# A change to a kernel

A Trainium2 kernel in raw Bass for eight cores. Each change is traced through the code before it is run; then its result is given, and at the end why.

## The inputs

From the reference program:

~~~python
kernel_name = 'mk_hybrid_d1_jaxref_r8_c9af60'
~~~

The reference program's inputs, by name, type and shape, before any split over the cores:

~~~text
L0_attn_a_hidden_states: float32 [8, 256, 128]
L0_attn_a_in_proj_w: float32 [512, 128]
L0_attn_a_conv_w: float32 [256, 1, 4]
L0_attn_a_conv_b: float32 [256]
L0_attn_a_A_log: float32 [4]
L0_attn_a_dt_w: float32 [4, 256]
L0_attn_a_dt_b: float32 [4]
L0_attn_a_B_w: float32 [256, 256]
L0_attn_a_C_w: float32 [256, 256]
L0_attn_a_D: float32 [4]
L0_attn_a_ln_w: float32 [256]
L0_attn_a_ln_b: float32 [256]
L0_attn_a_out_proj_w: float32 [128, 256]
L0_attn_b_W_DQ: float32 [64, 8]
L0_attn_b_W_UQ: float32 [8, 64]
L0_attn_b_W_DKV: float32 [128, 8]
L0_attn_b_W_UKV: float32 [16, 128]
L0_attn_b_W_QR: float32 [64, 8]
L0_attn_b_W_KR: float32 [64, 8]
L0_attn_b_W_O: float32 [8, 8]
L0_attn_b_q_norm_w: float32 [8]
L0_attn_b_k_norm_w: float32 [8]
L0_ffn_shared_w1: float32 [512, 128]
L0_ffn_shared_w2: float32 [128, 512]
L0_ffn_experts_w1: float32 [8, 512, 128]
L0_ffn_experts_w2: float32 [8, 128, 512]
L0_ffn_gate_w: float32 [8, 128]
~~~

## The kernel

This version passes the check below. Parts that the changes do not touch are left out, as marked.

~~~python
from contextlib import ExitStack
import numpy as np
import concourse.bass as bass
from concourse import mybir
F32 = mybir.dt.float32
F32R = mybir.dt.float32r
BF16 = mybir.dt.bfloat16
U32 = mybir.dt.uint32
I32 = mybir.dt.int32
ALU = mybir.AluOpType
ACT = mybir.ActivationFunctionType
AX = mybir.AxisListType
CORES = 8
P = 128
LN_EPS = 1e-5
RMS_EPS = 1.1920929e-07
MASKED = -1e30
def hybrid_kernel(nc, x, front_w, mamba_w, moe_w, latent_w, low_w, w_o_t, out):
    C, D = x.shape[1], x.shape[2]
    T = C * P
# ... lines 21 to 26 stand in the diff
    H = 16
    HD = D // H
    HG = 4
    NG = H // HG
    TILES = NG * C
    NSEC = 4
# ... lines 33 to 37 left out
    assert C == 2 and D == P and HALF == T and NE == 8
    with ExitStack() as ctx:
        def sb(name, shape, dt=F32, stack=ctx):
            return stack.enter_context(nc.sbuf_tensor(name, shape, dt))
        def sem(name):
            return ctx.enter_context(nc.semaphore(name))
        PS = ctx.enter_context(nc.psum_tensor("PS", [P, 8, 512], F32))
        X = sb("X", [P, C, D])
        ident = sb("ident", [P, 2 * P])
# ... lines 47 to 49 left out
        xn = sb("xn", [P, C, D])
# ... lines 51 to 62 left out
        latent_s = sb("latent_s", [P, 3 * HD])
        low_s = sb("low_s", [64, 4 * HD])
        w_o_s = sb("w_o_s", [HD, HD])
# ... lines 66 to 70 left out
        conv_w_s = field(front_s, KI * TAPS).rearrange("p (k t) -> p k t", k=KI)
        conv_b_s = field(front_s, KI)
        skip_s = field(front_s, KI)
        at[0] = 0
        dt_w_s = field(mamba_s, KI * NH).rearrange("p (k h) -> p k h", k=KI)
        bc_s = field(mamba_s, 2 * KI * DI)
        w_out_s = field(mamba_s, KI * D).rearrange("p (k n) -> p k n", k=KI)
        gate_w_s = field(mamba_s, NE)
        a_log_s, dt_b_s = (field(mamba_s, NH) for _ in range(2))
        ln_ws_s, ln_bs_s = (field(mamba_s, KI) for _ in range(2))
        qn_s, kn_s = (field(mamba_s, HD) for _ in range(2))
        small = sb("small", [HD, NSEC * HD])
        av = sb("av", [HD, HD])
        rep8 = sb("rep8", [HD, H, HD])
        wa_rep = sb("wa_rep", [P, NSEC * HD])
        w_all = sb("w_all", [P, NSEC, HG, HD])
# ... lines 87 to 105 left out
        mamba = ExitStack()
        raw = sb("raw", [P, 1 + NE, 2, HID], stack=mamba)
        xn_t = sb("xn_t", [P, TAPS - 1 + T], stack=mamba)
        w_tap = sb("w_tap", [P, TAPS, P], stack=mamba)
        conv_o = sb("conv_o", [P, T], stack=mamba)
        xs_t = sb("xs_t", [P, KI, T], stack=mamba)
# ... lines 112 to 122 stand in the diff
        dec = sb("dec", [P, NH, DEC], stack=mamba)
        mix = sb("mix", [P, NH, DEC], stack=mamba)
        yst = sb("yst", [P, C, 6], stack=mamba)
        ymv = sb("ymv", [P, C, 2], stack=mamba)
        ylg = sb("ylg", [P, C], stack=mamba)
        yrs = sb("yrs", [P, C], stack=mamba)
        gated = sb("gated", [P, C, DI], stack=mamba)
        g_t = sb("g_t", [P, C, DI], stack=mamba)
        mamba.close()
# ... lines 132 to 151 left out
        s_x = sem("s_x"); s_front = sem("s_front"); s_mw = sem("s_mw"); s_aw = sem("s_aw"); s_out = sem("s_out")
        s_raw = [sem(f"s_raw{k}") for k in range(1 + NE)]
        s_hi_a = sem("s_hi_a"); s_w_lo = sem("s_w_lo")
        s_const = sem("s_const"); s_ident = sem("s_ident"); s_rep = sem("s_rep"); s_head_in = sem("s_head_in")
        s_mv = sem("s_mv"); s_ln_lg = sem("s_ln_lg"); s_rs = sem("s_rs"); s_xn = sem("s_xn")
        s_stats = sem("s_stats"); s_x1 = sem("s_x1")
        s_zero = sem("s_zero"); s_xn_ps = sem("s_xn_ps"); s_xnt_a = sem("s_xnt_a"); s_xnt_d = sem("s_xnt_d")
        s_xc_ps = sem("s_xc_ps"); s_z_ps = sem("s_z_ps");
# ... lines 160 to 168 stand in the diff
        s_ob_ps = sem("s_ob_ps"); s_gated = sem("s_gated"); s_gt_ps = sem("s_gt_ps"); s_gt = sem("s_gt"); s_gt_d = sem("s_gt_d"); s_o_ps = sem("s_o_ps")
        s_ss = sem("s_ss"); s_sslg = sem("s_sslg"); s_rr = sem("s_rr")
        def pair(name):
            return [sem(f"{name}{m}") for m in range(2)]
        m_xt_ps = sem("m_xt_ps"); m_xh = pair("m_xh"); m_xl = sem("m_xl"); m_xt = pair("m_xt")
        m_lg_ps = sem("m_lg_ps"); m_lg = pair("m_lg"); m_gap = pair("m_gap"); m_th = pair("m_th")
        m_gates = pair("m_gates"); m_gates_ps = sem("m_gates_ps"); m_gates_t = pair("m_gates_t")
# ... lines 176 to 178 left out
        s_aw_ps = sem("s_aw_ps"); s_small = sem("s_small"); s_qrow = sem("s_qrow"); s_small2 = sem("s_small2")
        s_wrep = sem("s_wrep"); s_wall = sem("s_wall"); s_rowk = sem("s_rowk"); s_pads = sem("s_pads")
        s_xa_ps = sem("s_xa_ps"); s_xat = sem("s_xat"); s_qkvm_ps = sem("s_qkvm_ps"); s_sq = sem("s_sq"); s_kw = sem("s_kw")
        s_v = sem("s_v"); s_k2 = sem("s_k2"); s_q1 = sem("s_q1"); s_qhi = sem("s_qhi")
        s_qlo = sem("s_qlo"); s_khi = sem("s_khi"); s_klo = sem("s_klo"); s_kt_ps = sem("s_kt_ps"); s_qt_ps = sem("s_qt_ps")
        s_qt = sem("s_qt"); s_kz_a = sem("s_kz_a"); s_kz_d = sem("s_kz_d"); s_kt = sem("s_kt"); s_kz_p = sem("s_kz_p")
        s_seen = sem("s_seen"); s_m_ps = sem("s_m_ps"); s_max = sem("s_max")
        s_nm = sem("s_nm"); s_q2_ps = sem("s_q2_ps"); s_q2 = sem("s_q2"); s_e_ps = sem("s_e_ps"); s_exp = sem("s_exp")
        s_pv = sem("s_pv"); s_ot = sem("s_ot"); s_ot_d = sem("s_ot_d");
        s_ox = sem("s_ox"); s_or = sem("s_or"); s_div = sem("s_div")
        block = ctx.enter_context(nc.Block())
        EARLY = 4
        def rows(c):
            return slice(c * P, (c + 1) * P)
# ... lines 193 to 198 left out
        def chunks(n):
            return [slice(0, 2 * T)] if n < UNITS - 1 else [slice(0, T), slice(T, 2 * T)]
        def whole(n, cols):
            return PS[:, n % RING, cols] if n < UNITS - 1 else h_last[:, cols]
# ... lines 203 to 211 stand in the diff
        picked = picks[:, 32:32 + C * NE].rearrange("p (c e) -> p c e", c=C)
        ln_rs = [PS[:, 3 - c, 511:512] for c in range(C)]
        turned = PS[:, 6:6 + C, 0:P]
        def projected(bank, n):
            return PS[:, bank:bank + n, :].rearrange("p i (c n) -> p (i c) n", c=C)[:, :, 0:NSEC * HG * HD]
# ... lines 217 to 223 left out
        def wide(t, b, n):
            return part(t, b).rearrange("p t j e -> p (t j) e").unsqueeze(2).broadcast_to((P, TILES // 2 * HG, n, HD))
        @block.sync
        def _(sp):
            sp.dma_start(X[0:P // 2, :, :], x[0:P // 2]).then_inc(s_x, 16)
            sp.dma_start(front_s[0:P // 2, :], front_w[0:P // 2]).then_inc(s_front, 16)
            for dst, src in ((latent_s, latent_w), (low_s, low_w), (w_o_s, w_o_t)):
                sp.dma_start(dst[:, :], src).then_inc(s_aw, 16)
            sp.dma_start(mamba_s[:, :], mamba_w).then_inc(s_mw, 16)
            for k in range(1 + NE):
                sp.dma_start(raw[:, k, :, :], moe_w[k]).then_inc(s_raw[k], 16)
            for m in range(2):
# ... lines 236 to 238 left out
                for i, (e0, e1) in enumerate(((0, 2), (2, NE))):
                    sp.dma_start(gates_b[:, e0:e1, :].rearrange("p e t -> p (e t)"),
                                 gates_d[m][C * e0:C * e1, :].rearrange("(o j) p -> o (j p)", o=1)
                                 .broadcast_to((P, (e1 - e0) * T))).then_inc(m_gb[i][m], 16)
            sp.wait_ge(m_res[1], 1)
            sp.dma_start(out[:, 0, :], X[:, 0, :]).then_inc(s_out, 16)
            sp.wait_ge(s_out, 16 * C)
        @block.gpsimd
        def _(pool):
            def take_low(k, part):
                pool.wait_ge(s_hi_a, 2 * k + part + 1)
                pool.tensor_tensor(w_lo[:, k, part, :], raw[:, k, part, :], w_hi[:, k, part, :].bitcast(F32),
                                   ALU.subtract).then_inc(s_w_lo, 1)
            def constants():
                pool.memset(ident[:, :], 0.0).then_inc(s_const, 1)
                pool.wait_ge(s_const, 1)
                pool.affine_select(out=ident[:, 0:P], in_=ident[:, 0:P], compare_op=ALU.not_equal, fill=1.0,
# ... lines 256 to 258 left out
                pool.tensor_copy(rep8[:, :, :], ident[0:HD, 0:HD].unsqueeze(1).broadcast_to((HD, H, HD))).then_inc(s_rep, 1)
# ... lines 260 to 266 left out
                pool.tensor_tensor(head_in[:, :], head_of[:, 0:2 * HG], head_of[:, 2 * HG:H], ALU.add).then_inc(s_head_in, 1)
                pool.wait_ge(s_head_in, 1)
                pool.tensor_tensor(head_in[:, 0:HG], head_in[:, 0:HG], head_in[:, HG:2 * HG], ALU.add).then_inc(s_head_in, 1)
            def masks():
# ... lines 271 to 276 left out
                pool.affine_select(out=mask_st[:, :, :], in_=mask_st[:, :, :], compare_op=ALU.is_ge, fill=MASKED,
                                   base=0, pattern=[[0, 4], [1, P]], channel_multiplier=-1).then_inc(s_const, 1)
                pool.tensor_copy(ident_b[:, :], ident[:, 0:P]).then_inc(s_const, 1)
            def mamba_weights():
# ... lines 281 to 294 stand in the diff
                pool.tensor_tensor(w_all[:, :, :, :], wa_rep[:, :].rearrange("p (s e) -> p s e", s=NSEC).unsqueeze(2)
                                   .broadcast_to((P, NSEC, HG, HD)),
                                   head_in[:, 0:HG].unsqueeze(1).unsqueeze(3).broadcast_to((P, NSEC, HG, HD)),
                                   ALU.mult).then_inc(s_wall, 1)
# ... lines 299 to 313 left out
            def hide_future(g):
                pairs = [[0, HG], [1, P]]
                for c, at_ in enumerate((0, T)):
                    pool.wait_ge(s_exp, 2 * g + c + 1)
                    pool.affine_select(out=probs[:, g % 3, :, at_:at_ + P], in_=probs[:, g % 3, :, at_:at_ + P],
# ... lines 319 to 332 stand in the diff
            late_keys()
            pool.wait_ge(s_kz_p, HG)
            for g in range(NG - 1):
                hide_future(g)
        @block.scalar
        def _(act):
# ... lines 339 to 346 left out
            def round_high(k, part):
                act.wait_ge(s_raw[k], 16)
                act.copy(w_hi[:, k, part, :], raw[:, k, part, :]).then_inc(s_hi_a, 1)
            def mamba_act():
                act.dma_start(X[P // 2:P, :, :], x[P // 2:P]).then_inc(s_x, 16)
# ... lines 352 to 355 left out
                act.copy(xn_t[:, TAPS - 1:TAPS - 1 + P], PS[:, 0, 0:P]).then_inc(s_xnt_a, 1)
# ... lines 357 to 359 left out
                act.activation(xs_t[:, 0, :], PS[:, 2, 0:T], ACT.Silu, bias=conv_b_s[:, 0:1]).then_inc(s_xs, 1)
                act.wait_ge(s_tap, TAPS)
                act.activation(xs_t[:, 1, :], conv_o[:, :], ACT.Silu).then_inc(s_xs, 1)
# ... lines 363 to 365 left out
                act.wait_ge(s_nabs, 1)
                act.activation(u[:, :, :], nabs[:, :, :], ACT.Exp).then_inc(s_u, 1)
                act.wait_ge(s_u, 1)
                act.activation(lg[:, :, :], u[:, :, :], ACT.Ln, bias=1.0).then_inc(s_lg, 1)
                act.wait_ge(s_mw, 16)
                act.activation(ea[:, :], a_log_s, ACT.Exp).then_inc(s_ea, 1)
                act.wait_ge(s_la, 1)
# ... lines 373 to 382 stand in the diff
                    act.copy(c_t[:, k, :], PS[:, (1, 7)[k], 0:T]).then_inc(s_ct, 1)
                for k in range(1, EARLY):
                    for part in range(2):
                        round_high(k, part)
                def turned_gate(c):
                    act.wait_ge(s_zt_ps, c + 1)
                    act.copy(z_t[:, c, :], PS[:, 5 + c, 0:DI]).then_inc(s_zt, 1)
                turned_gate(0)
                act.wait_ge(s_gt_ps, 1)
                act.copy(g_t[:, 0, :], PS[:, 2, 0:DI]).then_inc(s_gt, 1)
                turned_gate(1)
                act.wait_ge(s_ymv, C)
# ... lines 395 to 407 stand in the diff
                    ln_root(3)
                    act.preload_act_table(ACT.Silu)
                def hidden(n):
                    act.wait_ge(m_up[m], n + 1)
                    if n >= RING:
                        act.wait_ge(m_lo[m], n - RING + 1)
                        act.wait_ge(m_down[m], n - RING + 1)
# ... lines 415 to 420 stand in the diff
                hidden(1)
                act.wait_ge(m_gap[m], 1)
                act.activation(th[:, :], gap[:, :], ACT.Tanh, scale=0.5).then_inc(m_th[m], 1)
# ... lines 424 to 427 left out
            def attn_act():
                both_logs()
                ln_root(2)
                for c in range(C):
                    act.wait_ge(s_xa_ps, c + 1)
                    act.copy(xa_t[:, rows(c)], turned[:, c, :]).then_inc(s_xat, 1)
# ... lines 434 to 443 left out
                def key_high(b):
                    act.wait_ge(s_k2, b + 1)
                    act.copy(slots(k_pad, b, 0, 2).bitcast(F32R), wide(k2, b, 2)).then_inc(s_khi, 1)
                def query_high(b):
                    act.wait_ge(s_q1, b + 1)
                    act.copy(slots(q_pad, b, 0, 3)[:, :, 0:3:2, :].bitcast(F32R), wide(q1, b, 2)).then_inc(s_qhi, 1)
                def value_columns(b):
                    act.wait_ge(s_k2, b + 1)
                    act.copy(part(v_pad, b)[:, :, :, 0:HD], section(b, 2)).then_inc(s_v, 1)
                def turned_keys(g):
                    act.wait_ge(s_kt_ps, 1)
                    for j in range(HG // 2):
                        lanes = slice(SLOT * j, SLOT * (j + 1))
                        act.copy(k_z[lanes, g, j, :], PS[lanes, 4, g * T:(g + 1) * T]).then_inc(s_kz_a, 1)
                def turned_queries(g):
                    act.wait_ge(s_qt_ps, 1)
                    act.copy(q_t[:, 0, g, :], PS[:, 7, g * T:(g + 1) * T]).then_inc(s_qt, 1)
                def queries_out(g):
                    act.wait_ge(s_q2_ps, g + 1)
                    act.copy(q_t[:, 1, g, :], PS[:, 3, 0:T]).then_inc(s_q2, 1)
                def values_out(g):
                    act.wait_ge(s_pv, g + 1)
                    act.copy(o_t[:, g, :], PS[:, o_bank(g), 0:T]).then_inc(s_ot, 1)
# ... lines 467 to 484 left out
                act.copy(k_t[:, :, :], PS[:, 5, :].rearrange("p (g t) -> p g t", g=2)).then_inc(s_kt, 1)
                act.wait_ge(s_qt_ps, 2)
                act.copy(q_t[:, 0, 2:NG, :], PS[:, 3, :].rearrange("p (g t) -> p g t", g=2)).then_inc(s_qt, 1)
                act.wait_ge(s_kt, 1)
                for j in range(HG):
                    lanes = slice(SLOT * j, SLOT * (j + 1))
                    act.copy(k_z[lanes, 2, j, :], k_t[lanes, 0, :]).then_inc(s_kz_a, 1)
# ... lines 492 to 511 left out
            act.dma_start(out[:, 1, :], X[:, 1, :]).then_inc(s_out, 16)
        @block.tensor
        def _(pe):
            eye = ident[:, 0:P]
            def keep_clock(n, bank):
                for _ in range(n):
                    pe.matmul(PS[:, bank, :], still[:, 0:P], still[:, :], start=True, stop=True)
            def mamba_pe():
                pe.wait_ge(s_ident, 1)
                for c in range(C):
                    pe.wait_ge(s_xn, c + 1)
                    pe.transpose(PS[:, c, 0:P], xn[:, c, :], eye).then_inc(s_xn_ps, 1)
                pe.wait_ge(s_front, 2 * 16)
                for t in range(TAPS):
                    mm = pe.transpose(tap_rows[:, t, :], conv_w_s[:, 0, t:t + 1].broadcast_to((P, P)), eye)
# ... lines 527 to 533 left out
                    mm = pe.matmul(PS[:, 2, 0:T], w_tap[:, t, :], xn_t[:, t:t + T], start=t == 0, stop=t == TAPS - 1)
                mm.then_inc(s_xc_ps, 1)
                for c in range(C):
                    first = TAPS - 1 + c * P
# ... lines 538 to 564 stand in the diff
                                     start=k == 0 and place == 0, stop=k == KI - 1 and (place == 1 or bank > 0))
                def turned_decays(half):
                    for h in (2 * half, 2 * half + 1):
                        for c in range(C):
                            at_ = (h % 2) * T + c * P
                            mm = pe.transpose(PS[:, 2 + half, at_:at_ + P], AB[:, c, h:h + 1].broadcast_to((P, P)), eye)
                    mm.then_inc(s_ab_ps, 1)
                project(0, 0, 0, 0, 0)
# ... lines 573 to 585 stand in the diff
                pe.wait_ge(s_bt, 1)
                lanes = [slice(HP * i, HP * (i + 1)) for i in range(2)]
                for k in range(KI):
                    pe.wait_ge(s_ct, k + 1)
# ... lines 590 to 594 left out
                pe.wait_ge(s_skip, KI)
                for c in range(C):
                    for k in range(KI):
                        pe.matmul(PS[:, c, k * P:(k + 1) * P], xs_t[:, k, rows(c)], skip_d[:, k, :], start=k == 0, stop=False)
                def y_first(h):
                    pe.wait_ge(s_mix, h + 1)
                    own = slice(h * HP, (h + 1) * HP)
                    return pe.matmul(PS[:, 0, own], mix[:, h, 0:P], xdt[:, 0, own], start=False, stop=h == NH - 1)
                def y_second(h):
                    own = slice(h * HP, (h + 1) * HP)
                    pe.matmul(PS[:, 1, own], mix[:, h, P:T], xdt[:, 0, own], start=False, stop=False)
                    return pe.matmul(PS[:, 1, own], mix[:, h, T:DEC], xdt[:, 1, own], start=False, stop=h == NH - 1)
# ... lines 607 to 614 left out
                def turned_gate(c):
                    for k in range(KI):
                        mm = pe.transpose(PS[:, 5 + c, k * P:(k + 1) * P], z_act[:, c, k * P:(k + 1) * P], eye)
                    mm.then_inc(s_zt_ps, 1)
# ... lines 619 to 625 stand in the diff
                    pe.wait_ge(s_gated, c + 1)
# ... lines 627 to 657 stand in the diff
                def up_weights(n, i):
                    e, h = n // 2, n % 2
                    return (w[:, e, 0, (2 * h + i) * P:(2 * h + i + 1) * P] for w in (w_hi, w_lo))
                def up_from_high(n, i):
# ... lines 662 to 694 left out
                    mm.then_inc(m_down[m], 1)
                def logits_of_rows():
                    pe.wait_ge(m_xt[m], 1)
                    for c in range(C):
# ... lines 699 to 704 stand in the diff
                up_from_high(1, 0)
                pe.wait_ge(m_xl, m + 1)
                up_from_low(0, 0)
                up_from_high(0, 1)
                up_from_low(0, 1).then_inc(m_up[m], 1)
                logits_of_rows()
# ... lines 711 to 716 stand in the diff
                        pe.wait_ge(m_lg[m], 1)
                        pe.wait_ge(m_gates[m], 1)
                        pe.transpose(PS[0:C * NE, 7, 0:P], gates[:, :, :].rearrange("p e c -> p (e c)"),
                                     eye).then_inc(m_gates_ps, 1)
# ... lines 721 to 724 left out
                for c in range(C):
                    pe.matmul(PS[:, 6 + c, 0:P], acc[:, rows(c)], eye, start=True, stop=False)
                for c in range(C):
                    pe.wait_ge(m_gated[m], NE + c + 1)
                    pe.matmul(PS[:, 6 + c, 0:P], gy[:, NE % 2, rows(c)], eye, start=False, stop=True).then_inc(m_acc_ps[m], 1)
            def attn_pe():
                keep_clock(9, 0)
                for c in range(C):
                    pe.wait_ge(s_xn, C * 2 + c + 1)
                    pe.transpose(turned[:, c, :], xn[:, c, :], eye).then_inc(s_xa_ps, 1)
                pe.wait_ge(s_wall, 1)
                for half in range(2):
                    for c in range(C):
                        pe.wait_ge(s_xat, c + 1)
                        for i in (2 * half, 2 * half + 1):
                            strip = slice(i * SLOT, (i + 1) * SLOT)
                            mm = pe.matmul(PS[:, i, c * 2 * P:c * 2 * P + NSEC * HG * HD], xa_t[strip, rows(c)],
                                           w_all[strip, :, :, :].rearrange("p s j e -> p (s j e)"), start=True, stop=True)
                    mm.then_inc(s_qkvm_ps, 1)
                keep_clock(11, 5)
                def turn_pad(pad, bank, at_, g):
                    for c in range(C):
                        mm = pe.transpose(PS[:, bank, at_ + c * P:at_ + (c + 1) * P],
                                          pad[:, C * g + c, :, :].rearrange("p j s -> p (j s)"), eye)
# ... lines 749 to 776 left out
                def second_maxima(g):
                    wide = m_banks(g)[0]
                    for b in range(2):
                        both = PS[:, wide + b, :].rearrange("p (j t) -> p j t", j=2)
                        for c in range(C):
                            mm = pe.matmul(both[:, :, rows(c)], q_t[:, 0, g, P:T], k_z[:, g, 2 * b:2 * b + 2, rows(c)],
# ... lines 783 to 831 left out
                def turn_keys(half):
                    pe.wait_ge(s_klo, half + 1)
                    turn_pad(k_pad, 4 + half, 0, 2 * half)
                    turn_pad(k_pad, 4 + half, T, 2 * half + 1).then_inc(s_kt_ps, 1)
                def turn_queries(half):
                    pe.wait_ge(s_qlo, half + 1)
                    turn_pad(q_pad, (7, 3)[half], 0, 2 * half)
                    turn_pad(q_pad, (7, 3)[half], T, 2 * half + 1).then_inc(s_qt_ps, 1)
# ... lines 840 to 844 left out
                keep_clock(3, 5)
# ... lines 846 to 874 left out
                for half in range(2):
                    for i in range(2):
                        g = 2 * half + i
# ... lines 878 to 881 left out
                        for c in range(C):
                            mm = pe.transpose(PS[:, 4 * half + c, i * P:(i + 1) * P], o_t[:, g, rows(c)], eye)
                    mm.then_inc(s_or, 1)
                keep_clock(12, 6)
# ... lines 886 to 890 left out
        def _(dve):
            def tile_stats(n, c):
                dve.bn_stats(ln_st[:, c, :], X[:, c, :]).then_inc(s_stats, 1)
                dve.wait_ge(s_stats, C * n + c + 1)
                dve.bn_aggr(ln_mv[:, c, :], ln_st[:, c, :]).then_inc(s_mv, 1)
            def normalise(n):
                for c in range(C):
                    dve.wait_ge(s_rs, C * n + c + 1)
                    dve.scalar_tensor_tensor(xn[:, c, :], X[:, c, :], ln_mv[:, c, 0:1], ln_rs[c].broadcast_to((P, D)),
                                             ALU.subtract, ALU.mult).then_inc(s_xn, 1)
            def convolution():
                dve.wait_ge(s_xc_ps, 1)
                dve.tensor_scalar(conv_o[:, :], PS[:, 3, 0:T], conv_w_s[:, 1, TAPS - 1:TAPS], conv_b_s[:, 1:2],
                                  ALU.mult, ALU.add).then_inc(s_tap, 1)
                for delay in range(1, TAPS):
                    dve.wait_ge(s_tap, delay)
                    dve.scalar_tensor_tensor(conv_o[:, delay:T], PS[:, 3, 0:T - delay],
                                             conv_w_s[:, 1, TAPS - 1 - delay:TAPS - delay], conv_o[:, delay:T],
# ... lines 909 to 935 stand in the diff
            def decays():
                def decay(h):
                    dve.wait_ge(s_ab_ps, h // 2 + 1)
                    a = PS[:, 2 + h // 2, (h % 2) * T:(h % 2 + 1) * T]
                    dve.tensor_tensor_scan(dec[:, h, 0:T], a, ident[:, :], 0.0, ALU.mult, ALU.add)
                    dve.tensor_tensor_scan(dec[:, h, T:DEC], a[:, P:T], ident[:, 0:P], 0.0, ALU.mult, ALU.add).then_inc(s_dec, 1)
                def weigh(h):
                    dve.wait_ge(s_dec, h + 1)
                    dve.wait_ge(s_g_ps, h + 1)
                    dve.tensor_tensor(mix[:, h, :], dec[:, h, :], PS[:, 4 + h, 0:DEC], ALU.mult).then_inc(s_mix, 1)
                for h in range(NH - 1):
                    decay(h)
                weigh(0)
                decay(NH - 1)
                for h in range(1, NH):
                    weigh(h)
            def gate_rows():
                for c in range(C):
# ... lines 954 to 958 left out
                    dve.scalar_tensor_tensor(gated[:, c, :], PS[:, c, 0:DI], ymv[:, c, 0:1], z_act[:, c, :],
                                             ALU.subtract, ALU.mult).then_inc(s_gated, 1)
                dve.wait_ge(s_gt_ps, C)
                dve.tensor_copy(g_t[:, 1, :], PS[:, 3, 0:DI]).then_inc(s_gt_d, 1)
            def mamba_dve():
# ... lines 964 to 971 left out
                def tap_weights(first):
                    own = slice(first, first + TAPS // 2)
                    dve.tensor_tensor(w_tap[:, own, :], w_in_s[:, 0:P].unsqueeze(1).broadcast_to((P, TAPS // 2, P)),
                                      tap_rows[:, own, :], ALU.mult).then_inc(s_w_tap, 1)
# ... lines 976 to 982 left out
                dve.wait_ge(s_mw, 16)
                dve.scalar_tensor_tensor(row_k[:, :, :], qn_s.unsqueeze(1).broadcast_to((P, HG, HD)), HD ** -0.5,
                                         kn_s.unsqueeze(1).broadcast_to((P, HG, HD)), ALU.mult, ALU.mult).then_inc(s_rowk, 1)
# ... lines 986 to 1002 stand in the diff
                    dve.wait_ge(m_xt_ps, C * m + c + 1)
                    dve.tensor_copy(XH[:, rows(c)], turned[:, c, :]).then_inc(m_xh[m], 1)
                dve.wait_ge(m_xh[m], C)
                dve.tensor_tensor(XL[:, :].rearrange("p (c t) -> p c t", c=C), turned,
                                  XH[:, :].rearrange("p (c t) -> p c t", c=C).bitcast(F32), ALU.subtract).then_inc(m_xl, 1)
                def low(n):
                    for i, cols in enumerate(chunks(n)):
                        dve.wait_ge(m_hi[m], n + 1 + i)
                        dve.tensor_tensor(h_lo[:, n % RING, cols], whole(n, cols), h_hi[:, n % RING, cols].bitcast(F32),
                                          ALU.subtract).then_inc(m_lo[m], 1)
                def best():
# ... lines 1014 to 1018 left out
                    dve.drain()
                    dve.tensor_copy(top_s, top[:, :, 0:2])
                    dve.drain()
                    dve.tensor_tensor(gap[:, :], top[:, :, 0], top_s[:, :, 1], ALU.subtract).then_inc(m_gap[m], 1)
                    for c in range(C):
                        dve.max_index(top_i[:, c, :], top[:, c, :], logits[:, c, :])
                def pick_experts():
                    dve.drain()
                    dve.tensor_copy(top_if, top_i[:, :, 0:2])
                    dve.wait_ge(s_const, 9)
                    dve.drain()
                    for i in range(2):
                        dve.tensor_tensor(pick[:, i, :, :], iota[:, :].unsqueeze(1).broadcast_to((P, C, NE)),
                                          top_if[:, :, i:i + 1].broadcast_to((P, C, NE)), ALU.is_equal)
                def gate_rows():
                    dve.wait_ge(m_th[m], 1)
                    for i in range(2):
                        dve.tensor_scalar(top_p[:, i, :], th[:, :], 0.5 - i, 0.5, ALU.mult, ALU.add)
                    dve.drain()
                    for i in range(2):
                        dve.tensor_tensor((pick[:, 0, :, :], picked)[i], pick[:, i, :, :],
                                          top_p[:, i, :].unsqueeze(2).broadcast_to((P, C, NE)), ALU.mult)
                    dve.drain()
                    dve.tensor_tensor(gates[:, :, :].rearrange("p e c -> p c e"), pick[:, 0, :, :], picked,
                                      ALU.add).then_inc(m_gates[m], 1)
                def gate(e):
                    dve.wait_ge(m_down[m], 2 * (e + 1))
                    o = PS[:, down_bank(e), 0:T]
                    if e == 0:
                        dve.tensor_copy(acc[:, :], o).then_inc(m_acc[m], 1)
                        dve.drain().then_inc(m_gated[m], 1)
# ... lines 1050 to 1054 left out
                    dve.tensor_tensor(gy[:, e % 2, :], gates_b[:, e - 1, :], o, ALU.mult).then_inc(m_gated[m], 1)
                def add(e):
                    dve.wait_ge(m_gated[m], e + 1)
                    dve.wait_ge(m_acc[m], e)
                    dve.tensor_tensor(acc[:, :], acc[:, :], gy[:, e % 2, :], ALU.add).then_inc(m_acc[m], 1)
                low(0)
                best()
                low(1)
                pick_experts()
                low(2)
                gate_rows()
                low(3)
# ... lines 1067 to 1069 left out
                for n in range(4, UNITS):
# ... lines 1071 to 1074 left out
                    low(n)
                    if n in expert_at:
                        add(expert_at[n])
                gate(NE - 1)
                add(NE - 1)
                dve.wait_ge(m_down[m], UNITS)
                for c in range(C):
                    dve.tensor_tensor(gy[:, NE % 2, rows(c)], gates_b[:, NE - 1, rows(c)], PS[:, down_bank(NE), rows(c)],
                                      ALU.mult).then_inc(m_gated[m], 1)
                for c in range(C):
                    dve.wait_ge(m_acc_ps[m], c + 1)
                    dve.tensor_tensor(X[:, c, :], X[:, c, :], PS[:, 6 + c, 0:P], ALU.add).then_inc(m_res[m], 1)
# ... lines 1087 to 1090 left out
            def attn_dve():
                normalise(2)
                dve.wait_ge(s_rowk, 1)
                def weigh_keys(b):
                    dve.wait_ge(s_sq, b + 1)
                    dve.tensor_tensor(part(kw, b), section(b, 1), row_k[:, :, :].unsqueeze(1).broadcast_to((P, 4, HG, HD)),
                                      ALU.mult).then_inc(s_kw, 1)
                def mean_squares(b):
                    dve.wait_ge(s_sq, b + 1)
                    dve.tensor_reduce(part(ss, b).rearrange("p t s j -> p (t s j)"),
                                      sq[:, 4 * b:4 * b + 4, :].rearrange("p t (n e) -> p (t n) e", e=HD),
                                      AX.X, ALU.add).then_inc(s_ss, 1)
                def roots(b, s):
                    return part(ss, b)[:, :, s, :].unsqueeze(3).broadcast_to((P, TILES // 2, HG, HD))
                def keys(b):
                    dve.wait_ge(s_kw, b + 1)
                    dve.wait_ge(s_rr, b + 1)
                    dve.tensor_tensor(part(k1, b), part(kw, b), roots(b, 1), ALU.mult)
                    dve.tensor_tensor(part(q1, b), section(b, 0), roots(b, 0), ALU.mult).then_inc(s_q1, 1)
                def rotated(b):
                    dve.drain()
                    dve.tensor_tensor(part(k2, b), part(k1, b), section(b, 3), ALU.add).then_inc(s_k2, 1)
                def key_low(b):
                    dve.wait_ge(s_khi, b + 1)
                    dve.tensor_tensor(slots(k_pad, b, 2, 1).bitcast(F32R), wide(k2, b, 1), slots(k_pad, b, 0, 1),
                                      ALU.subtract).then_inc(s_klo, 1)
                def query_low(b):
                    dve.wait_ge(s_qhi, b + 1)
                    dve.tensor_tensor(slots(q_pad, b, 1, 1).bitcast(F32R), wide(q1, b, 1), slots(q_pad, b, 0, 1),
                                      ALU.subtract).then_inc(s_qlo, 1)
# ... lines 1121 to 1140 left out
                for g in range(NG):
                    wide_, narrow = m_banks(g)
                    dve.wait_ge(s_m_ps, 2 * g + 1)
                    dve.tensor_reduce(neg_max[:, g, 0, :], PS[:, narrow, :].rearrange("p (j t) -> p j t", j=HG), AX.X, ALU.max,
                                      negate=True).then_inc(s_max, 1)
                    dve.wait_ge(s_m_ps, 2 * g + 2)
                    dve.tensor_reduce(neg_max[:, g, 1, :], PS[:, wide_:wide_ + 2, :].rearrange("p k (j t) -> p (k j) t", j=2),
                                      AX.X, ALU.max, negate=True).then_inc(s_max, 1)
# ... lines 1149 to 1152 left out
                    dve.tensor_tensor(nm_lo.bitcast(F32R), neg_max[:, g, :, :], nm_hi, ALU.subtract).then_inc(s_nm, 1)
# ... lines 1154 to 1157 left out
                def row_values(half):
                    return PS[:, 4 * half:4 * half + C, 0:2 * P].rearrange("p c (h e) -> p c h e", e=SLOT)
                def sums(half):
                    dve.wait_ge(s_or, half + 1)
                    dve.reciprocal(den[:, half], row_values(half)[:, :, :, HD]).then_inc(s_div, 1)
                def divided(half):
                    dve.wait_ge(s_div, 2 * half + 1)
                    dve.tensor_tensor(o_r[:, half], row_values(half)[:, :, :, 0:HD],
                                      den[:, half].unsqueeze(3).broadcast_to((P, C, H // 2, HD)), ALU.mult).then_inc(s_div, 1)
                def added(half):
                    dve.wait_ge(s_div, 2 * half + 2)
                    own = X[:, :, half * H // 2 * HD:(half + 1) * H // 2 * HD]
                    dve.tensor_tensor(own, own, o_r[:, half].rearrange("p c h e -> p c (h e)"), ALU.add).then_inc(s_ox, 1)
# ... lines 1171 to 1183 left out
def kernel(**inputs):
# ... lines 1185 to 1196 left out
    shared = dict(
        front_w=np.concatenate([a["in_proj_w"].T, on_partitions(a["conv_w"].reshape(-1, a["conv_w"].shape[-1])),
                                on_partitions(a["conv_b"].reshape(-1, 1)),
                                on_partitions(np.repeat(a["D"], a["in_proj_w"].shape[0] // 2 // len(a["D"])).reshape(-1, 1))], axis=1),
# ... lines 1201 to 1219 left out
~~~

## The check

Each version is built for the chip and then run in the instruction-level simulator with its race detector on. The run must end, and the outputs must be finite and agree with the reference within bounds. A version can fail by a data race, a semaphore race, a deadlock, NaN or inf, wrong values, a read of memory that it has not written, or a refusal by the build. The simulator fills memory that was never written with NaN and refuses most reads of bytes that still belong to an earlier tile. The race detector takes semaphore waits and drains, with what follows from them, as order. Queue order serves between TensorE's matmuls and transposes, except in the row-tile case below; on another engine it does not order a compute instruction's write after an earlier compute instruction's read, whatever the distance. It also counts as data races, when nothing orders them, two engines on one PSUM bank and 32-partition quadrant, reads included; two matmuls from different row tiles of one tiling mode into one bank and quadrant; and two Pool instructions in which different Q7 cores both read or both write the same 16 partitions, the cores being counted from each operand's start partition. A wait on an engine's compute instruction covers its earlier compute instructions. Most reads of SBUF or PSUM bytes last written under another tensor's name are refused, padding included.

## Change 1, to the kernel above

~~~diff
--- before.py
+++ after.py
@@ -21,6 +21,7 @@
     KI, NH, TAPS = 2, 4, 4
     DI = KI * P
     HP = DI // NH
+    HEAD = HP + NH
     NE = moe_w.shape[0] - 1
     HID = moe_w.shape[3]
     HALF = HID // 2
@@ -112,11 +113,12 @@
         z_act = sb("z_act", [P, C, DI], stack=mamba)
         xdt = sb("xdt", [P, C, DI], stack=mamba)
         ea = sb("ea", [P, NH], stack=mamba)
-        nabs, vp, u, lg, DT_s, la, AB = (sb(f"dt_{n}", [P, C, NH], stack=mamba)
-                                         for n in ("nabs", "vp", "u", "lg", "DT", "la", "AB"))
+        v_half, v, nabs, vp, q, u, lg, DT_s, la, AB = (sb(f"dt_{n}", [P, C, NH], stack=mamba)
+                                                       for n in ("half", "v", "nabs", "vp", "q", "u", "lg", "DT", "la", "AB"))
         b_t = sb("b_t", [P, KI, T], stack=mamba)
         c_t = sb("c_t", [P, KI, T], stack=mamba)
         skip_d = sb("skip_d", [P, KI, P], stack=mamba)
+        turn_w = sb("turn_w", [P, KI, 2 * HEAD], stack=mamba)
         wo_w = sb("wo_w", [P, KI, D], stack=mamba)
         wo_b = sb("wo_b", [P, KI, D], stack=mamba)
         z_t = sb("z_t", [P, C, DI], stack=mamba)
@@ -160,9 +162,9 @@
         s_tap_row = sem("s_tap_row"); s_w_tap = sem("s_w_tap"); s_tap = sem("s_tap")
         s_z = sem("s_z"); s_zt_ps = sem("s_zt_ps"); s_zt = sem("s_zt"); s_wo = sem("s_wo");
         s_skip = sem("s_skip"); s_v_ps = sem("s_v_ps")
-        s_xs = sem("s_xs"); s_ea = sem("s_ea")
+        s_turn_w = sem("s_turn_w"); s_xs = sem("s_xs"); s_ea = sem("s_ea")
         s_nabs = sem("s_nabs"); s_u = sem("s_u"); s_lg = sem("s_lg")
-        s_la = sem("s_la"); s_ab = sem("s_ab"); s_b_ps = sem("s_b_ps"); s_c_ps = sem("s_c_ps"); s_xr_ps = sem("s_xr_ps")
+        s_la = sem("s_la"); s_ab = sem("s_ab"); s_b_ps = sem("s_b_ps"); s_c_ps = sem("s_c_ps")
         s_bt = sem("s_bt"); s_ct = sem("s_ct"); s_xdt = sem("s_xdt")
         s_ab_ps = sem("s_ab_ps"); s_dec = sem("s_dec"); s_g_ps = sem("s_g_ps"); s_mix = sem("s_mix")
         s_y_ps = sem("s_y_ps"); s_yst = sem("s_yst"); s_ymv = sem("s_ymv"); s_ylg = sem("s_ylg"); s_yrs = sem("s_yrs")
@@ -203,9 +205,10 @@
         DOWN_BANKS = (4, 6, 7, 5)
         def down_bank(e):
             return DOWN_BANKS[e % len(DOWN_BANKS)]
-        x_rows = PS[:, 5:5 + C, 0:KI * P]
-        v, w, e_w, r_w, DT, v_raw = (PS[:, 3, T + C * NH * i:T + C * NH * (i + 1)].rearrange("p (c h) -> p c h", c=C)
-                                     for i in range(6))
+        x_and_steps = PS[:, 5:5 + C, 0:NH * HEAD]
+        x_rows = x_and_steps.rearrange("p c (h e) -> p c h e", h=NH)[:, :, :, 0:HP]
+        v_parts = [x_and_steps[:, :, 2 * HEAD * (k + 1) - NH:2 * HEAD * (k + 1)] for k in range(KI)]
+        w, n_r, DT = (PS[:, 3, T + C * NH * i:T + C * NH * (i + 1)].rearrange("p (c h) -> p c h", c=C) for i in range(3))
         tap_rows = PS[:, 4, :].rearrange("p (t n) -> p t n", t=TAPS)
         picks = PS[:, 5, 384:512]
         top_s, top_if, top_p = (picks[:, 4 * i:4 * (i + 1)].rearrange("p (a b) -> p a b", a=2) for i in range(3))
@@ -281,14 +284,18 @@
                 pool.wait_ge(s_front, 2 * 16)
                 for k in range(KI):
                     pool.tensor_scalar(skip_d[:, k, :], ident[:, 0:P], skip_s[:, k:k + 1], None, ALU.mult).then_inc(s_skip, 1)
+            def turning_weights():
+                pool.memset(turn_w[:, :, :], 0.0).then_inc(s_turn_w, 1)
+                pool.wait_ge(s_turn_w, 1)
+                for k in range(KI):
+                    pool.tensor_copy(turn_w[:, k, :].rearrange("p (h e) -> p h e", h=2)[:, :, 0:HP],
+                                     ident[:, 0:P].rearrange("p (h e) -> p h e", h=2)).then_inc(s_turn_w, 1)
             def output_weights():
                 pool.wait_ge(s_mw, 16)
+                pool.tensor_copy(turn_w[:, :, 2 * HEAD - NH:2 * HEAD], dt_w_s).then_inc(s_turn_w, 1)
                 for t, by in ((wo_b, ln_bs_s), (wo_w, ln_ws_s)):
                     for k in range(KI):
                         pool.tensor_scalar(t[:, k, :], w_out_s[:, k, :], by[:, k:k + 1], None, ALU.mult).then_inc(s_wo, 1)
-            def query_row():
-                pool.wait_ge(s_small, 3)
-                pool.tensor_tensor(small[:, 3 * HD:4 * HD], small[:, 3 * HD:4 * HD], qn_s[0:HD, :], ALU.mult).then_inc(s_qrow, 1)
             def attention_weights():
                 pool.wait_ge(s_wrep, 1)
                 pool.wait_ge(s_head_in, 2)
@@ -319,14 +326,13 @@
                                        compare_op=ALU.is_ge, fill=0.0, base=0, pattern=pairs,
                                        channel_multiplier=-1).then_inc(s_seen, 1)
             constants()
+            turning_weights()
             mamba_weights()
             masks()
             output_weights()
             for k in range(1 + NE):
                 for part in range(2):
                     take_low(k, part)
-                if k == 1:
-                    query_row()
                 if k == NE - 1:
                     attention_weights()
             attention_pads()
@@ -373,10 +379,6 @@
                 act.activation(AB[:, :, :], la[:, :, :], ACT.Exp, scale=-1.0).then_inc(s_ab, 1)
                 act.wait_ge(s_b_ps, 1)
                 act.copy(b_t[:, :, :], PS[:, 0, :].rearrange("p (q t) -> p q t", q=KI)).then_inc(s_bt, 1)
-                act.wait_ge(s_aw_ps, 1)
-                act.copy(av[:, :], PS[0:HD, 7, 4 * HD:5 * HD]).then_inc(s_small, 1)
-                act.mul(small[:, 3 * HD:4 * HD], PS[0:HD, 7, 3 * HD:4 * HD], HD ** -0.5).then_inc(s_small, 1)
-                act.copy(small[:, 0:2 * HD], PS[0:HD, 7, 0:2 * HD]).then_inc(s_small, 1)
                 for k in range(KI):
                     round_high(0, k)
                     act.wait_ge(s_c_ps, k + 1)
@@ -395,13 +397,14 @@
                 act.activation(ylg[:, :], ymv[:, :, 1], ACT.Ln, bias=LN_EPS).then_inc(s_ylg, 1)
                 act.wait_ge(s_ylg, 1)
                 act.activation(yrs[:, :], ylg[:, :], ACT.Exp, scale=-0.5).then_inc(s_yrs, 1)
-                act.wait_ge(s_aw_ps, 2)
-                act.copy(small[:, 2 * HD:3 * HD], PS[0:HD, 7, 5 * HD:6 * HD]).then_inc(s_small2, 1)
                 for part in range(2):
                     round_high(EARLY, part)
-                act.wait_ge(s_aw_ps, 3)
-                act.copy(wa_rep[:, :], PS[:, 7, 0:NSEC * HD]).then_inc(s_wrep, 1)
+                act.wait_ge(s_aw_ps, 1)
+                act.copy(av[:, :], PS[0:HD, 0, 4 * HD:5 * HD]).then_inc(s_small, 1)
+                act.copy(small[:, 0:2 * HD], PS[0:HD, 0, 0:2 * HD]).then_inc(s_small, 1)
                 ln_root(1)
+                act.wait_ge(s_aw_ps, 2)
+                act.copy(small[:, 2 * HD:3 * HD], PS[0:HD, 1, 0:HD]).then_inc(s_small2, 1)
                 act.preload_act_table(ACT.Silu)
             def moe_act(m):
                 if m == 1:
@@ -415,6 +418,9 @@
                     for cols in chunks(n):
                         act.activation(h_hi[:, n % RING, cols], PS[:, n % RING, cols], ACT.Silu)
                         act.activation(whole(n, cols), PS[:, n % RING, cols], ACT.Silu).then_inc(m_hi[m], 1)
+                if m == 0:
+                    act.wait_ge(s_aw_ps, 3)
+                    act.copy(wa_rep[:, :], PS[:, 2, 0:NSEC * HD]).then_inc(s_wrep, 1)
                 act.wait_ge(m_xl, m + 1)
                 act.copy(xt[:, :].rearrange("p (c t) -> p c t", c=C), turned).then_inc(m_xt[m], 1)
                 hidden(0)
@@ -538,27 +544,14 @@
                     mm = pe.matmul(PS[:, 4, c * DI:(c + 1) * DI], xn_t[:, first:first + P], w_in_s[:, DI:2 * DI],
                                    start=True, stop=True)
                 mm.then_inc(s_z_ps, 1)
-                def rows_of_x(k):
+                pe.wait_ge(s_mw, 16)
+                pe.wait_ge(s_turn_w, 2 + KI)
+                for k in range(KI):
+                    pe.wait_ge(s_xs, k + 1)
                     for c in range(C):
-                        mm = pe.transpose(x_rows[:, c, k * P:(k + 1) * P], xs_t[:, k, rows(c)], eye)
-                    return mm
-                def attention_products():
-                    pe.wait_ge(s_aw, 16 * 3)
-                    low = [low_s[:, i * HD:(i + 1) * HD] for i in range(4)]
-                    dkv, uk, uv = (latent_s[:, i * HD:(i + 1) * HD] for i in range(3))
-                    for i, a, b in ((0, low[0], low[1]), (1, dkv, uk), (3, low[3], low[2]), (4, uv, dkv)):
-                        mm = pe.matmul(PS[0:HD, 7, i * HD:(i + 1) * HD], a, b, start=True, stop=True)
-                    mm.then_inc(s_aw_ps, 1)
-                attention_products()
-                pe.wait_ge(s_mw, 16)
-                pe.wait_ge(s_xs, 2)
-                for c in range(C):
-                    for k in range(KI):
-                        mm = pe.matmul(v_raw[:, c, :], xs_t[:, k, rows(c)], dt_w_s[:, k, :], start=c == 0 and k == 0,
-                                       stop=c == C - 1 and k == KI - 1)
+                        mm = pe.matmul(x_and_steps[:, c, 2 * HEAD * k:2 * HEAD * (k + 1)], xs_t[:, k, rows(c)], turn_w[:, k, :],
+                                       start=True, stop=True)
                 mm.then_inc(s_v_ps, 1)
-                rows_of_x(0)
-                rows_of_x(1).then_inc(s_xr_ps, 1)
                 def project(bank, weights, n, place, k):
                     first = (weights * KI + k) * DI + n * P
                     return pe.matmul(PS[:, bank, place * T:(place + 1) * T], bc_s[:, first:first + P], xs_t[:, k, :],
@@ -573,13 +566,12 @@
                 project(0, 0, 0, 0, 1)
                 project(0, 0, 1, 1, 0)
                 project(0, 0, 1, 1, 1).then_inc(s_b_ps, 1)
+                project(1, 1, 0, 0, 0)
                 pe.wait_ge(s_ab, 1)
                 turned_decays(0)
-                project(1, 1, 0, 0, 0)
                 project(1, 1, 0, 0, 1).then_inc(s_c_ps, 1)
                 pe.wait_ge(s_xdt, 1)
                 turned_decays(1)
-                pe.wait_ge(s_small, 3)
                 project(7, 1, 1, 0, 0)
                 project(7, 1, 1, 0, 1).then_inc(s_c_ps, 1)
                 pe.wait_ge(s_z, 1)
@@ -619,7 +611,7 @@
                 def norm_biases(c):
                     pe.wait_ge(s_zt, c + 1)
                     for k in range(KI):
-                        mm = pe.matmul(PS[:, 4, c * D:(c + 1) * D], z_t[:, c, k * P:(k + 1) * P], wo_b[:, k, :],
+                        mm = pe.matmul(PS[:, (4, 7)[c], c * D:(c + 1) * D], z_t[:, c, k * P:(k + 1) * P], wo_b[:, k, :],
                                        start=k == 0, stop=k == KI - 1)
                     mm.then_inc(s_ob_ps, 1)
                 def turned_rows(c):
@@ -627,31 +619,40 @@
                     for k in range(KI):
                         mm = pe.transpose(PS[:, 2 + c, k * P:(k + 1) * P], gated[:, c, k * P:(k + 1) * P], eye)
                     mm.then_inc(s_gt_ps, 1)
+                def output(c):
+                    pe.wait_ge((s_gt, s_gt_d)[c], 1)
+                    for k in range(KI):
+                        mm = pe.matmul(PS[:, 5 + c, 0:D], g_t[:, c, k * P:(k + 1) * P], wo_w[:, k, :],
+                                       start=k == 0, stop=k == KI - 1)
+                    mm.then_inc(s_o_ps, 1)
+                def attention_products():
+                    pe.wait_ge(s_aw, 16 * 3)
+                    low = [low_s[:, i * HD:(i + 1) * HD] for i in range(4)]
+                    dkv, uk, uv = (latent_s[:, i * HD:(i + 1) * HD] for i in range(3))
+                    for i, a, b in ((0, low[0], low[1]), (1, dkv, uk), (3, low[3], low[2]), (4, uv, dkv)):
+                        mm = pe.matmul(PS[0:HD, 0, i * HD:(i + 1) * HD], a, b, start=True, stop=True)
+                    mm.then_inc(s_aw_ps, 1)
                 turned_gate(0)
                 turned_rows(0)
                 turned_gate(1)
                 pe.wait_ge(s_wo, KI)
                 norm_biases(0)
-                pe.matmul(PS[0:HD, 7, 5 * HD:6 * HD], av[:, :], w_o_s[:, :], start=True, stop=True).then_inc(s_aw_ps, 1)
+                pe.wait_ge(s_wo, 2 * KI)
                 turned_rows(1)
+                output(0)
                 norm_biases(1)
-                pe.wait_ge(s_wo, 2 * KI)
-                for c in range(C):
-                    pe.wait_ge((s_gt, s_gt_d)[c], 1)
-                    for k in range(KI):
-                        mm = pe.matmul(PS[:, 5 + c, 0:D], g_t[:, c, k * P:(k + 1) * P], wo_w[:, k, :],
-                                       start=k == 0, stop=k == KI - 1)
-                    mm.then_inc(s_o_ps, 1)
+                output(1)
+                attention_products()
+                pe.wait_ge(s_small, 1)
+                pe.matmul(PS[0:HD, 1, 0:HD], av[:, :], w_o_s[:, :], start=True, stop=True).then_inc(s_aw_ps, 1)
+            def repeated_weights():
                 pe.wait_ge(s_small2, 1)
                 pe.wait_ge(s_qrow, 1)
                 pe.wait_ge(s_rep, 1)
-                pe.matmul(PS[:, 7, 0:NSEC * HD], rep8[:, :, :].rearrange("e h f -> e (h f)"), small[:, :],
+                pe.matmul(PS[:, 2, 0:NSEC * HD], rep8[:, :, :].rearrange("e h f -> e (h f)"), small[:, :],
                           start=True, stop=True).then_inc(s_aw_ps, 1)
-                keep_clock(6, 1)
             def moe_pe(m):
                 def turn_rows():
-                    if m == 0:
-                        pe.wait_ge(s_wrep, 1)
                     for c in range(C):
                         pe.wait_ge(s_xn, C * (1 + 2 * m) + c + 1)
                         pe.transpose(turned[:, c, :], xn[:, c, :], eye).then_inc(m_xt_ps, 1)
@@ -699,6 +700,8 @@
                         mm = pe.matmul(PS[:, 7, c * NE:(c + 1) * NE], xt[:, rows(c)], gate_w_s, start=True, stop=True)
                     mm.then_inc(m_lg_ps, 1)
                 turn_rows()
+                if m == 0:
+                    repeated_weights()
                 pe.wait_ge(m_xh[m], C)
                 pe.wait_ge(s_w_lo, 1)
                 up_from_high(0, 0)
@@ -711,6 +714,8 @@
                 up_from_low(1, 0)
                 up_from_high(1, 1)
                 up_from_low(1, 1).then_inc(m_up[m], 1)
+                if m == 0:
+                    pe.wait_ge(s_wrep, 1)
                 up(2)
                 for n in range(UNITS):
                     if n == 3:
@@ -909,27 +914,27 @@
                                              ALU.mult, ALU.add).then_inc(s_tap, 1)
             def step_sizes():
                 dve.wait_ge(s_v_ps, 1)
-                dve.tensor_tensor(v, v_raw, dt_b_s.unsqueeze(1).broadcast_to((P, C, NH)), ALU.add)
+                dve.tensor_tensor(v_half[:, :, :], v_parts[0], dt_b_s.unsqueeze(1).broadcast_to((P, C, NH)), ALU.add)
                 dve.drain()
-                dve.tensor_scalar(vp[:, :, :], v, 0.0, None, ALU.max)
+                dve.tensor_tensor(v[:, :, :], v_half[:, :, :], v_parts[1], ALU.add)
                 dve.drain()
-                dve.scalar_tensor_tensor(nabs[:, :, :], vp[:, :, :], -2.0, v, ALU.mult, ALU.add).then_inc(s_nabs, 1)
+                dve.scalar_tensor_tensor(nabs[:, :, :], v[:, :, :], -1.0, v[:, :, :], ALU.mult, ALU.min).then_inc(s_nabs, 1)
+                dve.tensor_scalar(vp[:, :, :], v[:, :, :], 0.0, None, ALU.max)
+                dve.drain()
                 dve.wait_ge(s_u, 1)
                 dve.tensor_scalar(w, u[:, :, :], 1.0, None, ALU.add)
+                dve.tensor_tensor(q[:, :, :], vp[:, :, :], u[:, :, :], ALU.add)
                 dve.drain()
-                dve.scalar_tensor_tensor(e_w, w, -1.0, u[:, :, :], ALU.add, ALU.subtract)
-                dve.drain()
-                dve.tensor_tensor(r_w, vp[:, :, :], e_w, ALU.subtract)
+                dve.scalar_tensor_tensor(n_r, w, -1.0, q[:, :, :], ALU.add, ALU.subtract)
                 dve.wait_ge(s_lg, 1)
                 dve.drain()
-                dve.tensor_tensor(DT, lg[:, :, :], r_w, ALU.add)
+                dve.tensor_tensor(DT, lg[:, :, :], n_r, ALU.subtract)
                 dve.wait_ge(s_ea, 1)
                 dve.drain()
                 dve.tensor_tensor(la[:, :, :], DT, ea[:, :].unsqueeze(1).broadcast_to((P, C, NH)), ALU.mult).then_inc(s_la, 1)
                 dve.tensor_copy(DT_s[:, :, :], DT)
                 dve.drain()
-                dve.wait_ge(s_xr_ps, 1)
-                dve.tensor_tensor(heads(xdt[:, :, :]), heads(x_rows),
+                dve.tensor_tensor(heads(xdt[:, :, :]), x_rows,
                                   DT_s[:, :, :].unsqueeze(3).broadcast_to((P, C, NH, HP)), ALU.mult).then_inc(s_xdt, 1)
             def heads(t):
                 return t.rearrange("p c (h e) -> p c h e", h=NH)
@@ -986,17 +991,19 @@
                 step_sizes()
                 decays()
                 gate_rows()
-                dve.wait_ge(s_ob_ps, C)
-                dve.tensor_tensor(X[:, :, :], X[:, :, :], PS[:, 4, 0:C * D].rearrange("p (c n) -> p c n", c=C),
-                                  ALU.add).then_inc(s_x1, 1)
                 dve.wait_ge(s_yrs, 1)
-                dve.wait_ge(s_x1, 1)
-                for c in range(C):
+                for c in range(C):
+                    dve.wait_ge(s_ob_ps, c + 1)
+                    dve.tensor_tensor(X[:, c, :], X[:, c, :], PS[:, (4, 7)[c], c * D:(c + 1) * D], ALU.add).then_inc(s_x1, 1)
                     dve.wait_ge(s_o_ps, c + 1)
+                    dve.wait_ge(s_x1, 2 * c + 1)
                     dve.scalar_tensor_tensor(X[:, c, :], PS[:, 5 + c, 0:D], yrs[:, c:c + 1], X[:, c, :],
                                              ALU.mult, ALU.add).then_inc(s_x1, 1)
-                    dve.wait_ge(s_x1, c + 2)
+                    dve.wait_ge(s_x1, 2 * c + 2)
                     tile_stats(1, c)
+                dve.wait_ge(s_small, 2)
+                dve.scalar_tensor_tensor(small[:, 3 * HD:4 * HD], PS[0:HD, 0, 3 * HD:4 * HD], HD ** -0.5, qn_s[0:HD, :],
+                                         ALU.mult, ALU.mult).then_inc(s_qrow, 1)
             def moe_dve(m):
                 normalise(1 + 2 * m)
                 for c in range(C):
~~~

### Trace

1. The diff, hunk by hunk.
 - `HEAD = HP + NH` = 68.
 - SBUF: `v_half`, `v`, `q` (32 bytes each per partition) and `turn_w` [128, 2, 136] join the mamba stack.
 - Semaphores: `s_turn_w` in, `s_xr_ps` out.
 - PSUM names: `x_and_steps` is banks 5 and 6, columns 0:272. `x_rows` and `v_parts` are views of it. `w, n_r, DT` lie in bank 3 from column 256.
 - Pool: `turning_weights` and a dt copy in; `query_row` out.
 - ACT: attention copies move to banks 0 and 1, and `wa_rep` into `moe_act`.
 - PE: x turn and step product become one matmul; `project(1,...)` moves up; `norm_biases` uses banks 4 and 7; attention products move late; `repeated_weights` writes bank 2.
 - DVE: new `step_sizes`, residual add per `c`, query row on DVE.

2. Shapes of the merged product. T = 256, DI = 256, HP = 64. For k=0 the output columns are 0:136, for k=1 136:272. `turn_w[:, k, :]` seen as (h=2, e=68) holds identity halves at 0:64 and 68:132, and the dt weights at 132:136. `x_rows` with h=4, e=68 takes 0:64, 68:132, 136:200, 204:268, which are heads 0 to 3. `v_parts[0]` is 132:136 and `v_parts[1]` 268:272, four columns each, matching NH. The indices agree. The k=1 matmul with `start=True` clears the bank's bits but not k=0's data, and nothing accumulates there afterwards, so both survive.

3. Who writes `turn_w` before PE reads it? Pool's memset gives `s_turn_w` 1, and `pool.wait_ge(s_turn_w, 1)` orders the two identity copies (2, 3). The dt copy in `output_weights`, after `pool.wait_ge(s_mw, 16)`, gives 4 on columns disjoint from those copies. PE waits for `2 + KI` = 4. Every Pool operand in these writes of `turn_w` starts at partition 0, so the same cores serve the same partitions. Could Pool fail to get there? The printed part of `mamba_weights` waits on a DMA, and `take_low`, which needs ACT, comes after. No cycle shows.

4. Banks 5 and 6 on PE. `pe.wait_ge(s_xs, k + 1)` asks 1, then 2, matching ACT's two Silu increments. Readers are DVE's `v_parts` and `x_rows`; `s_v_ps` is attached to the last of the four matmuls, so the removed `s_xr_ps` wait is covered. The next PE writes to those banks are the `PS[:, 4 + h]` products, after `pe.wait_ge(s_xdt, 1)`. In between PE writes banks 0, 1, 2, then 3 (after `s_xdt`) and 7.

5. Arithmetic of `step_sizes`. `nabs` = min(-v, v) = -|v|; `vp` = max(v, 0); u = exp(-|v|); w = u + 1; q = vp + u; n_r = (w - 1) - q; DT = lg - n_r = lg + vp - ((w - 1) - u). The old form was lg + (vp - ((w - 1) - u)), the same value. With vp = 0, q is exactly u, so small steps keep the correction; with vp > 0 the rounding is relative to a larger sum.

6. Order inside it. A drain stands between `v_half` and `v`, between `v` and `nabs`/`vp`, after `vp`, after `w`/`q`, before `DT` and before `la`. `u` is read after `s_u`. Each instruction has at most one PSUM tensor input: `n_r` takes w from PSUM and q from SBUF, `DT` takes lg from SBUF and n_r from PSUM. The Trainium skill's rule that a second PSUM input reads as zeros is therefore not met. Bank 3 is next written by `turned_decays(1)`, after `s_xdt`.

7. `project(1, 1, 0, 0, 0)` before `s_ab`: is bank 1 free? It held the xn transpose, whose copies into `xn_t` feed the convolution's matmuls. Those run before `s_xc_ps`, and the Silu behind `s_xs` comes later still. The deciding waits in lines 527 to 533 are left out, but the earlier `project(0, ...)` and the `s_xs` chain put both copies behind. The open group in bank 1 is interrupted only by transposes into bank 2, which leave bank 1's bits alone. Removing `pe.wait_ge(s_small, 3)` costs nothing for bank 7, since no attention product goes there now.

8. Bank 7 in `norm_biases(1)`. The last reader was `weigh(3)` on `PS[:, 7, 0:DEC]`; `y_first(3)` waits for `s_mix` 4. ACT's `c_t` copy is behind `s_ct` 2. DVE for c=0 reads bank 4 after `s_ob_ps` 1 while PE may write bank 7, so no bank is shared. `output(0)` writes bank 5, whose ACT reader is behind `s_zt` 1; `output(1)` writes bank 6 behind `s_zt` 2. `s_wo` reaches 2·KI before either output.

9. Residual counts. c=0: add gives `s_x1` 1, wait 1, fused op gives 2, wait 2, stats. c=1: 3, wait 3, 4, wait 4. All four increments come from DVE in order, so no wait can be met by a different one.

10. Attention products in bank 0. DVE's last reads of banks 0 and 1 are in `gate_rows`; `turned_rows(1)` waits for `s_gated` 2, before `attention_products`. ACT copies at `s_aw_ps` 1: av gives `s_small` 1, the next copy 2. PE waits for 1, then writes bank 1 while ACT or DVE still reads bank 0: separate banks. DVE waits for `s_small` 2, so ACT and DVE never read bank 0 together. Its operands are one PSUM input and `qn_s[0:HD]`, all from partition 0.

11. Bank reuse by the experts. `up_from_high(0, 0)` may write bank 0 while DVE reads the query row? `repeated_weights` has `pe.wait_ge(s_qrow, 1)` and stands before it; its `s_small2` wait guards bank 1 likewise. `small` is complete then: 0:16 and 16:24 behind `s_small2`, 24:32 behind `s_qrow`.

12. Bank 2 for the repeated product. `ln_rs[1]` is `PS[:, 2, 511:512]`, written by ACT and read by DVE's normalise. `turn_rows` waits for `s_xn` 4 first, so both are finished. ACT's `wa_rep` copy waits for `s_aw_ps` 3, and `pe.wait_ge(s_wrep, 1)` precedes `up(2)`, which writes bank 2. The removed `s_wrep` wait in `turn_rows` guarded bank 7; DVE's bank 6 and 7 reads end before `s_xn` 3.

13. Cycles. ACT waits `s_aw_ps` 1 before `ln_root(1)`; PE reaches it through `output(1)`, needing ACT and DVE work already issued, Pool's `s_wo` from `output_weights` and the DMAs on `s_aw`. DVE's `s_small` 2 does not depend on `ln_root`. In `moe_act`, `s_aw_ps` 3 needs normalise(1), `s_small2` and `s_qrow`, all earlier. Pool's wait on `s_wrep` comes after and feeds none of these.

14. Space. The stack grows by 1088 + 96 bytes; the total cannot be formed from printed lines. The semaphore count is unchanged. Tiles that reuse the mamba bytes are left out, with their waits.

15. Weighing. No fault follows from the printed lines. The riskiest new access is the repeated product in bank 2, amid ACT's and DVE's use of `ln_rs`; it is closed by `s_xn` in `turn_rows` and `pe.wait_ge(s_wrep, 1)` before `up(2)`. The version is expected to pass, with residual risk in the unseen overlaps.

Verdict before the run: it passes the check (chance of passing: 85 in 100).

### Result

The version passed the check.

## Why change 1 passed

A near version failed with a data race:

~~~text
PsumBankConflict: PSUM bank conflict (core 0): DVE READ(PS) and the earlier Activation WRITE(PS) both use PSUM bank 3, partitions 0-31, and nothing orders them: the earlier instruction is Activation instruction #36 and engine DVE is only synchronized with Activation instructions through #34.
Prior Instruction I-263 : ACT Activation wait:S[s_ln_lg]>=3 out=[dt.float32@PS_set+2047:[[4096, 128], [1, 1]]] in=[dt.float32@ln_lg_set:[[2, 128], [1, 1]], 0, -0.5, 0] func=ActivationFunctionType.Exp  update:S[s_rs]++1
[cut]
~~~

From that version to this one:

~~~diff
--- before.py
+++ after.py
@@ -401,9 +401,9 @@
                     round_high(EARLY, part)
                 act.wait_ge(s_aw_ps, 1)
-                act.copy(av[:, :], PS[0:HD, 3, 4 * HD:5 * HD]).then_inc(s_small, 1)
-                act.copy(small[:, 0:2 * HD], PS[0:HD, 3, 0:2 * HD]).then_inc(s_small, 1)
+                act.copy(av[:, :], PS[0:HD, 0, 4 * HD:5 * HD]).then_inc(s_small, 1)
+                act.copy(small[:, 0:2 * HD], PS[0:HD, 0, 0:2 * HD]).then_inc(s_small, 1)
                 ln_root(1)
                 act.wait_ge(s_aw_ps, 2)
-                act.copy(small[:, 2 * HD:3 * HD], PS[0:HD, 2, 0:HD]).then_inc(s_small2, 1)
+                act.copy(small[:, 2 * HD:3 * HD], PS[0:HD, 1, 0:HD]).then_inc(s_small2, 1)
                 act.preload_act_table(ACT.Silu)
             def moe_act(m):
@@ -631,5 +631,5 @@
                     dkv, uk, uv = (latent_s[:, i * HD:(i + 1) * HD] for i in range(3))
                     for i, a, b in ((0, low[0], low[1]), (1, dkv, uk), (3, low[3], low[2]), (4, uv, dkv)):
-                        mm = pe.matmul(PS[0:HD, 3, i * HD:(i + 1) * HD], a, b, start=True, stop=True)
+                        mm = pe.matmul(PS[0:HD, 0, i * HD:(i + 1) * HD], a, b, start=True, stop=True)
                     mm.then_inc(s_aw_ps, 1)
                 turned_gate(0)
@@ -645,6 +645,5 @@
                 attention_products()
                 pe.wait_ge(s_small, 1)
-                pe.matmul(PS[0:HD, 2, 0:HD], av[:, :], w_o_s[:, :], start=True, stop=True).then_inc(s_aw_ps, 1)
-                keep_clock(2, 1)
+                pe.matmul(PS[0:HD, 1, 0:HD], av[:, :], w_o_s[:, :], start=True, stop=True).then_inc(s_aw_ps, 1)
             def repeated_weights():
                 pe.wait_ge(s_small2, 1)
@@ -1004,5 +1003,5 @@
                     tile_stats(1, c)
                 dve.wait_ge(s_small, 2)
-                dve.scalar_tensor_tensor(small[:, 3 * HD:4 * HD], PS[0:HD, 3, 3 * HD:4 * HD], HD ** -0.5, qn_s[0:HD, :],
+                dve.scalar_tensor_tensor(small[:, 3 * HD:4 * HD], PS[0:HD, 0, 3 * HD:4 * HD], HD ** -0.5, qn_s[0:HD, :],
                                          ALU.mult, ALU.mult).then_inc(s_qrow, 1)
             def moe_dve(m):
~~~

The easiest place to break was DVE's new query-row read beside the layer-norm root. ACT's `ln_root(1)` follows the `small[:, 0:2 * HD]` copy, and `ln_rs = [PS[:, 3 - c, 511:512] for c in range(C)]` puts its results in banks 3 and 2. DVE's `dve.wait_ge(s_small, 2)` covers ACT only through that copy, so the read and the root are unordered.

They may overlap because the read is `PS[0:HD, 0, 3 * HD:4 * HD]`, in bank 0. The near version read bank 3. Its message names the ACT write at PS+2047, which is 3·512 + 511, or `ln_rs[0]`, and says DVE is synchronized with Activation only through #34 while the write is #36. The DVE instruction is cut from the message, but the query-row read is the only DVE line that differs between the two versions, and the conflict is gone once it reads bank 0. The rule is the checker's: two engines on one bank and 32-partition quadrant, reads included, whatever the columns. The Trainium skill reports the same collision on silicon.

The near version also put the `av` product in bank 2 after `pe.wait_ge(s_small, 1)`, which does not order it with the root's write of `ln_rs[1]`. That is a likely second conflict, not run to a message; bank 1 avoids it.

Bank 0 then stays safe from the expert matmuls through `pe.wait_ge(s_qrow, 1)`, and bank 1 through `pe.wait_ge(s_small2, 1)`, both in `repeated_weights()`.

On a chip. No chip run of this version is shown, and a pass in the simulator leaves that open.

The trace in hindsight. The forecast was right. Steps 10 and 11 come closest to deciding it: the products in banks 0 and 1, the ACT and DVE reads of bank 0, and the waits on `s_qrow` and `s_small2` before the experts. One check is missing: step 10 does not compare the query-row read with the `ln_root(1)` write. Step 12 names `ln_rs[1]` in bank 2 only for the later repeated product, and step 15 calls that the riskiest access; the near version failed at bank 3, `ln_rs[0]`. Steps 7 and 8 rest partly on left-out lines, step 14 leaves the space total open, and the body of `ln_root` is not printed. The result settles space; it settles the unseen overlaps for the simulator only.

To carry over. When a PSUM result moves to another bank or its reader to another engine, list every single-column resident of that bank, such as `ln_rs`, and check that the reader's wait orders it with that column's writer as well as with the producer.
